# A change to a kernel

A Trainium2 kernel in raw Bass. Each change is traced through the code before it is run; then its result is given, and at the end why.

## The inputs

From the reference program:

~~~python
kernel_name = 'mk_adaln_ffn_d2_seqx_r8_380e8b'
~~~

The reference program's inputs, by name, type and shape:

~~~text
x: float32 [128, 32, 512]
cond_128: float32 [128, 128]
fside_S_0: float32 [32]
L0_cond_W0: float32 [128, 128]
L0_cond_b0: float32 [128]
L0_cond_W1: float32 [128, 128]
L0_cond_b1: float32 [128]
L0_cond_W2: float32 [128, 8]
L0_cond_b2: float32 [8]
L0_cond_weight: float32 [8, 32, 32, 1]
L0_cond_bias_k: float32 [8, 32]
L0_ffn_W_base: float32 [512, 512]
L0_ffn_b_base: float32 [512]
L0_ffn_lora_A: float32 [16, 8, 512]
L0_ffn_lora_B: float32 [16, 512, 8]
L0_ffn_router_W: float32 [16, 512]
L0_ffn_router_b: float32 [16]
L0_ffn_domain_prior: float32 [16]
L0_ffn_active: int32 [4]
L1_cond_weight: float32 [32, 8, 9]
L1_cond_c_weight: float32 [32, 128]
L1_ffn_base_W: float32 [512, 512]
L1_ffn_gate_W: float32 [28, 512]
L1_ffn_lora_A: float32 [28, 8, 512]
L1_ffn_lora_B: float32 [28, 512, 8]
~~~

## The kernel

This version passes the check below. Parts that the changes do not touch are left out, as marked.

~~~python
import numpy as np
import concourse.bass as bass
from concourse import mybir
from contextlib import ExitStack
P = 128
BATCH, CH, D = 128, 32, 512
BT = P // CH
NT = BATCH // BT
HC = D // P
NPH, NQ = 4, D // 4
GROUPS, GC, TAPS = 4, 8, 9
CG = BT * GROUPS
WIN = 12
KIM = WIN * GC
NQP = NQ + 2
E0, ACT0, R = 16, 4, 8
L0N = ACT0 * R
Z0N = L0N + ACT0
E1 = 28
L1N = E1 * R
H1N = L1N + E1
HB = L1N // 2
K1 = HB + 1
K0 = 3 * L0N + 5
MK = 8
SCALING = 2.0
EPS = 1e-12
UNROLL, LAG = 4, 2
C_COND, C_W0, C_W1, C_W2, C_B2, C_B0, C_B1, C_FS, C_CW = 0, 128, 256, 384, 392, 400, 401, 402, 403
C_END = C_CW + CH
class Tile:
# ... lines 32 to 35 left out
    def n(self):
        return self.c if self.i is None else self.i * UNROLL + self.c
    def mod(self, m):
        return self.c % m
    def over(self, m):
        return self.c // m if self.i is None else self.i * (UNROLL // m) + self.c // m
    def live(self):
        return self.i is not None or 0 <= self.c < NT
def steps(engine, step, first, last, loop_from, loops):
    for c in range(first, loop_from):
        step(Tile(None, c))
    with engine.Fori(0, loops) as i:
        for u in range(UNROLL):
            step(Tile(i, loop_from + u))
    for c in range(loop_from + loops * UNROLL, last + 1):
        step(Tile(None, c))
def build(nc, x, pack, kw, experts, router, active, b_base, w0, w1, a1, b1, wc, out):
# ... lines 53 to 57 left out
    with ctx:
        def sb(name, shape, dt=f32):
            return ctx.enter_context(nc.sbuf_tensor(name, shape, dt))
        def pb(name):
            return ctx.enter_context(nc.psum_tensor(name, [P, 512], f32))
        def sem(name):
            return ctx.enter_context(nc.semaphore(name))
        scratch = nc.dram_tensor("x1_scratch", (NT, P, NPH, NQP), f32, kind="Internal").ap()
        pack_sb = sb("pack_sb", [P, C_END])
        kw_sb = sb("kw_sb", [BT * MK, CH + 1, P])
        exp_sb = sb("exp_sb", [P, 2, D])
# ... lines 69 to 90 stand in the diff
        pick_bias = sb("pick_bias", [1, K0])
        pick_rs1 = sb("pick_rs1", [P, K1], f32r)
        minus_lo_row = sb("minus_lo_row", [P, 1])
        iota_slot = sb("iota_slot", [P, ACT0, R], i32)
# ... lines 95 to 98 left out
        sel = sb("sel", [P, K0])
        sel_r = sb("sel_r", [E0, ACT0])
        mask_c = sb("mask_c", [P, BT])
        mask_t = sb("mask_t", [P, NT])
        m1 = sb("m1", [P, BATCH])
        m2 = sb("m2", [P, BATCH])
        am = sb("am", [P, MK])
# ... lines 106 to 110 left out
        att_m = sb("att_m", [P, BT, MK])
        att_t = sb("att_t", [BT * MK, NT])
        beta0 = sb("beta0", [P, NT])
        beta1 = sb("beta1", [P, NT])
        beta5 = sb("beta5", [P, NT, 5])
        rs0 = sb("rs0", [P, Z0N])
        vcol = sb("vcol", [E0, 1])
        vcol2 = sb("vcol2", [E0, 1])
        vmat = sb("vmat", [E0, P])
        vrow = sb("vrow", [P, ACT0])
# ... lines 121 to 130 stand in the diff
        z0_sum = sb("z0_sum", [P, 1])
        z0_rec = sb("z0_rec", [P, 1])
        alpha = sb("alpha", [P, ACT0])
        g0 = sb("g0", [P, L0N])
        g0s = sb("g0s", [P, K0])
# ... lines 136 to 141 stand in the diff
        top = sb("top", [P, 8])
        top_i = sb("top_i", [P, 8], u32)
# ... lines 144 to 151 left out
        gate = sb("gate", [P, E1])
        g1 = sb("g1", [P, 2, K1])
# ... lines 154 to 161 stand in the diff
        x_loaded = [sem(f"x_loaded{n}") for n in range(4)]
        x1_stored = [sem(f"x1_stored{n}") for n in range(4)]
        win_loaded = [sem(f"win_loaded{n}") for n in range(2)]
        y_stored = [sem(f"y_stored{n}") for n in range(2)]
        zeroed_id, ident_done, ones_done, picks_zeroed = sem("zeroed_id"), sem("ident_done"), sem("ones_done"), sem("picks_zeroed")
        picks_done, iotas_done, mix_zeroed, x1_padded = sem("picks_done"), sem("iotas_done"), sem("mix_zeroed"), sem("x1_padded")
        g1_padded, lomask_0, lomask_1, lomask_2, lomask_done = sem("g1_padded"), sem("lomask_0"), sem("lomask_1"), sem("lomask_2"), sem("lomask_done")
        masks_done, u1_mm, m1_done = sem("masks_done"), sem("u1_mm"), sem("m1_done")
        u2_mm, m2_done = sem("u2_mm"), sem("m2_done")
# ... lines 171 to 180 stand in the diff
        rs0_mm, rs0_done, vlog_done, vcol2_done, vmat_done = sem("rs0_mm"), sem("rs0_done"), sem("vlog_done"), sem("vcol2_done"), sem("vmat_done")
        vrow_mm, vrow_done, z_mul_done, z_add_done = sem("vrow_mm"), sem("vrow_done"), sem("z_mul_done"), sem("z_add_done")
# ... lines 183 to 195 stand in the diff
        g1_tr, g1t_hi_done, g1t_lo_done = sem("g1_tr"), sem("g1t_hi_done"), sem("g1t_lo_done")
# ... lines 197 to 215 stand in the diff
            sp.dma_start(act_sb[:], active).then_inc(ld_act, 16)
            sp.dma_start(kw_sb[:], kw.rearrange("k (o p) -> k o p", p=P)).then_inc(ld_kw, 16)
# ... lines 218 to 240 stand in the diff
                if (s + -3).live():
                    v = s + -3
                    after(sp, y_done, v)
                    sp.dma_start(out_v[v.n()], y_sb[:, v.mod(2), :]).then_inc(y_stored[v.mod(2)], 16)
                if s.live():
                    after(sp, x1_done, s)
                    sp.dma_start(scratch[s.n()], x1[:, s.mod(4)]).then_inc(x1_stored[s.mod(4)], 16)
# ... lines 248 to 251 left out
        def _(pool):
# ... lines 253 to 259 left out
            pool.memset(minus_lo_row[:], 0.0).then_inc(lomask_0, 1)
            pool.wait_ge(lomask_0, 1)
            pool.memset(minus_lo_row[2 * L0N:3 * L0N], -1.0).then_inc(lomask_1, 1)
            pool.wait_ge(lomask_1, 1)
            pool.affine_select(out=minus_lo_row[:], in_=minus_lo_row[:], compare_op=ALU.not_equal, fill=-1.0,
                               base=-(3 * L0N + 2), pattern=[[0, 1]], channel_multiplier=1).then_inc(lomask_2, 1)
# ... lines 266 to 282 stand in the diff
                    after(pool, g0_tr, s, -1)
                    pool.tensor_copy(g0s[:, 3 * L0N:K0], beta5[:, s.n(), :]).then_inc(g0_beta_done, 1)
                if (s + -LAG).live():
                    v = s + -LAG
                    if v.i is None and v.c == 0:
# ... lines 288 to 294 stand in the diff
            act.wait_ge(u1_mm, 1)
            nc.scalar.activation(m1[:], p_c0[:, 0:P], ACT.Gelu, bias=pack_sb[:, C_B0:C_B0 + 1]).then_inc(m1_done, 1)
            act.wait_ge(u2_mm, 1)
            nc.scalar.activation(m2[:], p_c0[:, 0:P], ACT.Gelu, bias=pack_sb[:, C_B1:C_B1 + 1]).then_inc(m2_done, 1)
            act.wait_ge(eps_done, 1)
# ... lines 300 to 352 stand in the diff
                                         accum_out=t_sum[:]).then_inc(t_exp_done, 1)
            steps(act, step, -1, NT + 2, 3, 7)
        @block.vector
        def _(dve):
# ... lines 357 to 374 left out
            V.tensor_tensor(sel_r[:], iota_row[:], act_sb[0:E0, :], ALU.is_equal).then_inc(sel_r_done, 1)
            dve.wait_ge(act8_done, 1)
            dve.wait_ge(sel_zeroed, 1)
            for n in range(3):
                V.tensor_tensor(sel[:, n * L0N:(n + 1) * L0N].rearrange("p (s r) -> p s r", r=R), iota_slot[:],
                                act8[:].unsqueeze(2).to_broadcast([P, ACT0, R]), ALU.is_equal).then_inc(sel_done, 1)
# ... lines 381 to 391 stand in the diff
            V.tensor_scalar(att[:], am_exp[:], am_rec[:], None, ALU.mult).then_inc(att_done, 1)
            dve.wait_ge(att_done, 1)
            dve.wait_ge(masks_done, 2)
# ... lines 395 to 417 stand in the diff
            dve.wait_ge(beta5_hi, 1)
            V.tensor_tensor(beta5[:, :, 1], beta0[:], beta5[:, :, 0], ALU.subtract).then_inc(beta5_lo, 1)
# ... lines 420 to 422 left out
            dve.wait_ge(vlog_done, 1)
            V.tensor_tensor(vmat[:, 0:1], vcol[:], rt_sb[:, D:D + 1], ALU.add).then_inc(vcol2_done, 1)
# ... lines 425 to 433 stand in the diff
            dve.wait_ge(z_mul_done, 1)
            dve.wait_ge(vrow_done, 1)
            V.tensor_tensor(z_add[:, :, L0N:Z0N], z_add[:, :, L0N:Z0N],
# ... lines 437 to 450 stand in the diff
                    V.reciprocal(z0_rec[:], z0_sum[:]).then_inc(z0_rec_done, 1)
# ... lines 452 to 454 left out
                    V.tensor_tensor(g0[:].rearrange("p (s r) -> p s r", r=R), z0[:, 0:L0N].rearrange("p (s r) -> p s r", r=R),
                                    alpha[:].unsqueeze(2).to_broadcast([P, ACT0, R]), ALU.mult).then_inc(g0_done, 1)
                    after(dve, g0_done, s)
                    after(dve, g0_tr, s, -1)
                    V.tensor_copy(g0s[:, 0:3 * L0N].rearrange("p (a n) -> p a n", n=L0N)[:, 0:3:2, :].bitcast(f32r),
# ... lines 460 to 478 stand in the diff
                    after_dma(dve, y_stored, v, -2)
                    V.tensor_tensor(y_sb[:, v.mod(2), :].rearrange("p (q f) -> p f q", f=NPH),
                                    p_y1[:].rearrange("p (f q) -> p f q", f=NPH), x1[:, v.mod(4), :, 1:1 + NQ],
                                    ALU.add).then_inc(y_done, 1)
# ... lines 483 to 502 stand in the diff
                    if v.i is None and v.c == 0:
                        dve.wait_ge(rs1_done, 1)
                        dve.wait_ge(beta1_done, BT)
# ... lines 506 to 537 left out
            steps(dve, step, -1, NT + 2, 3, 7)
# ... lines 539 to 559 stand in the diff
            pe.wait_ge(ld_rt, 16)
            for c in range(HC):
                mm(p_h1[:, c * Z0N:c * Z0N + L0N], exp_sb[:, 0, c * P:(c + 1) * P], sel[:, 0:L0N], start=True, stop=True)
# ... lines 563 to 681 stand in the diff
def lay_out(i):
    f = np.float32
    pack = np.zeros((P, C_END), f)
# ... lines 685 to 691 left out
    pack[:, C_FS] = np.tile(i["fside_S_0"], BT)
# ... lines 693 to 697 left out
    experts = np.stack([i["L0_ffn_lora_A"].reshape(P, D),
                        by_phase(i["L0_ffn_lora_B"].transpose(0, 2, 1).reshape(P, D))], 1)
    router = np.concatenate([i["L0_ffn_router_W"], i["L0_ffn_router_b"][:, None], i["L0_ffn_domain_prior"][:, None]], 1)
    w0 = by_phase(i["L0_ffn_W_base"].T).reshape(HC, P, D).transpose(1, 0, 2)
# ... lines 702 to 713 stand in the diff
        "router": c(router), "active": c(np.broadcast_to(i["L0_ffn_active"], (P, ACT0))),
        "b_base": c(by_phase(i["L0_ffn_b_base"])[None, :]), "w0": c(w0.reshape(P, -1)), "w1": c(w1), "a1": c(a1),
        "b1": c(b1.reshape(HB, -1)), "wc": c(wc.reshape(KIM, -1)),
# ... lines 717 to 728 left out
~~~

## The check

Each version is built for the chip and then run in the instruction-level simulator with its race detector on. The run must end, and the outputs must be finite and agree with the reference within bounds. A version can fail by a data race, a semaphore race, a deadlock, NaN or inf, wrong values, a read of memory that it has not written, or a refusal by the build. The simulator fills memory that was never written with NaN and refuses most reads of bytes that still belong to an earlier tile.

## Change 1, to the kernel above

~~~diff
--- before.py
+++ after.py
@@ -69,22 +69,22 @@
         rt_sb = sb("rt_sb", [E0, D + 2])
         act_sb = sb("act_sb", [P, ACT0], i32)
         bb_sb = sb("bb_sb", [1, D])
-        w_sb = sb("w_sb", [P, 2, HC, D])
+        w0_sb = sb("w0_sb", [P, HC, D])
+        w1_sb = sb("w1_sb", [P, HC, D])
         a1_sb = sb("a1_sb", [P, HC, H1N])
         b1_sb = sb("b1_sb", [HB, 2, D])
         wc_sb = sb("wc_sb", [KIM, GROUPS, NPH * GC])
-        w_hi = sb("w_hi", [P, 2, HC, D], f32r)
-        w_lo = sb("w_lo", [P, 2, HC, D], f32r)
-        a0_hi = sb("a0_hi", [P, HC, Z0N], f32r)
-        a0_lo = sb("a0_lo", [P, HC, Z0N], f32r)
+        w0_hi = sb("w0_hi", [P, HC, Z0N + D], f32r)
+        w0_lo = sb("w0_lo", [P, HC, Z0N + D], f32r)
+        w1_hi = sb("w1_hi", [P, HC, D], f32r)
+        w1_lo = sb("w1_lo", [P, HC, D], f32r)
         a1_hi = sb("a1_hi", [P, HC, H1N], f32r)
         a1_lo = sb("a1_lo", [P, HC, H1N], f32r)
         b0_round = sb("b0_round", [K0, D], f32r)
         b0_stack = sb("b0_stack", [K0, D], f32r)
         b1_hi = sb("b1_hi", [K1, 2, D], f32r)
         b1_lo = sb("b1_lo", [K1, 2, D], f32r)
-        mix_hi = sb("mix_hi", [P, NT, P], f32r)
-        mix_lo = sb("mix_lo", [P, NT, P], f32r)
+        mix = sb("mix", [P, NT, P])
         ident = sb("ident", [P, P])
         ones_r = sb("ones_r", [P, P], f32r)
         pick_rs0 = sb("pick_rs0", [P, K0], f32r)
@@ -121,10 +121,8 @@
         z_add = sb("z_add", [P, NT, Z0N])
         rs1 = sb("rs1", [P, H1N])
         x_sb = sb("x_sb", [P, 4, D])
-        x_hi = sb("x_hi", [P, 2, D], f32r)
-        x_lo = sb("x_lo", [P, 2, D], f32r)
-        c0_hi = sb("c0_hi", [P, D], f32r)
-        c0_lo = sb("c0_lo", [P, D], f32r)
+        c0_hi = sb("c0_hi", [P, 2, D], f32r)
+        c0_lo = sb("c0_lo", [P, 2, D], f32r)
         z0 = sb("z0", [P, Z0N])
         z0_nmax = sb("z0_nmax", [P, 1])
         z0_exp = sb("z0_exp", [P, ACT0])
@@ -136,6 +134,7 @@
         g0t = sb("g0t", [K0, P], f32r)
         x1 = sb("x1", [P, 4, NPH, NQP])
         win = sb("win", [KIM, 2, CG, NQ])
+        cv = sb("cv", [P, D])
         c1_hi = sb("c1_hi", [P, NPH, P], f32r)
         c1_lo = sb("c1_lo", [P, NPH, P], f32r)
         h1 = sb("h1", [P, H1N])
@@ -154,8 +153,12 @@
         g1t_hi = sb("g1t_hi", [K1, 2, P], f32r)
         g1t_lo = sb("g1t_lo", [K1, 2, P], f32r)
         y_sb = sb("y_sb", [P, 2, D])
-        p_c0, p_y0, p_z0, p_g0 = pb("p_c0"), pb("p_y0"), pb("p_z0"), pb("p_g0")
-        p_c1, p_y1, p_h1, p_g1 = pb("p_c1"), pb("p_y1"), pb("p_h1"), pb("p_g1")
+        p_c0, p_y0a, p_y0b, p_g = pb("p_c0"), pb("p_y0a"), pb("p_y0b"), pb("p_g")
+        p_cv, p_c1, p_h1, p_y1 = pb("p_cv"), pb("p_c1"), pb("p_h1"), pb("p_y1")
+        p_g1t = p_g[0:K1, 0:2 * P].rearrange("p (a n) -> p a n", a=2)
+        p_g0t = p_g[0:K0, 2 * P:3 * P]
+        NY = D // 2
+        p_y0 = (p_y0a[:, Z0N:Z0N + NY], p_y0b[:, 0:NY])
         ld_pack, ld_kw, ld_exp, ld_rt = sem("ld_pack"), sem("ld_kw"), sem("ld_exp"), sem("ld_rt")
         ld_act, ld_bb, ld_w0, ld_w1 = sem("ld_act"), sem("ld_bb"), sem("ld_w0"), sem("ld_w1")
         ld_a1, ld_b1, ld_wc = sem("ld_a1"), sem("ld_b1"), sem("ld_wc")
@@ -171,10 +174,11 @@
         am_mm, am_done, am_max_done, am_exp_done = sem("am_mm"), sem("am_done"), sem("am_max_done"), sem("am_exp_done")
         am_rec_done, att_done, att_m_done, att_t_mm, att_t_done = sem("am_rec_done"), sem("att_done"), sem("att_m_done"), sem("att_t_mm"), sem("att_t_done")
         beta1_mm, beta1_done, beta0_mm, beta0_done = sem("beta1_mm"), sem("beta1_done"), sem("beta0_mm"), sem("beta0_done")
-        mix_mm, mix_hi_done, mix_lo_done = sem("mix_mm"), sem("mix_hi_done"), sem("mix_lo_done")
+        mix_mm, mix_a_done, mix_b_done = sem("mix_mm"), sem("mix_a_done"), sem("mix_b_done")
         iota_e_done, act8_done, sel_zeroed, sel_done, sel_r_done = sem("iota_e_done"), sem("act8_done"), sem("sel_zeroed"), sem("sel_done"), sem("sel_r_done")
         a0_mm, a0_hi_done, a0_lo_done = sem("a0_mm"), sem("a0_hi_done"), sem("a0_lo_done")
-        w_hi_done, w_lo_done = sem("w_hi_done"), sem("w_lo_done")
+        w0_hi_done, w0_lo_done = sem("w0_hi_done"), sem("w0_lo_done")
+        w1_hi_done, w1_lo_done = sem("w1_hi_done"), sem("w1_lo_done")
         a1_hi_done, a1_lo_done = sem("a1_hi_done"), sem("a1_lo_done")
         b0_mm, b0_round_done, b0_done = sem("b0_mm"), sem("b0_round_done"), sem("b0_done")
         b1_mm, b1_hi_done, b1_lo_done = sem("b1_mm"), sem("b1_hi_done"), sem("b1_lo_done")
@@ -183,13 +187,13 @@
         rs1_mm, rs1_done = sem("rs1_mm"), sem("rs1_done")
         beta5_ones, beta5_hi, beta5_lo, beta5_done = sem("beta5_ones"), sem("beta5_hi"), sem("beta5_lo"), sem("beta5_done")
         eps_done = sem("eps_done")
-        x_hi_done, x_lo_done = sem("x_hi_done"), sem("x_lo_done")
+        cv_mm, cv_done = sem("cv_mm"), sem("cv_done")
         c0_mm, c0_hi_done, c0_lo_done = sem("c0_mm"), sem("c0_hi_done"), sem("c0_lo_done")
         z0_mm, z0_done, z0_nmax_done, z0_exp_done = sem("z0_mm"), sem("z0_done"), sem("z0_nmax_done"), sem("z0_exp_done")
         z0_rec_done, alpha_done, g0_done, g0_hi_done = sem("z0_rec_done"), sem("alpha_done"), sem("g0_done"), sem("g0_hi_done")
         g0_lo_done, g0_beta_done = sem("g0_lo_done"), sem("g0_beta_done")
         g0_tr, g0t_done, y0_mm, x1_done = sem("g0_tr"), sem("g0t_done"), sem("y0_mm"), sem("x1_done")
-        c1_mm, c1_hi_done, c1_lo_done = sem("c1_mm"), sem("c1_hi_done"), sem("c1_lo_done")
+        c1_tr, c1_hi_done, c1_lo_done = sem("c1_tr"), sem("c1_hi_done"), sem("c1_lo_done")
         h1_mm, logits_done, h1_done, top_done, top_i_done, ntop_done = sem("h1_mm"), sem("logits_done"), sem("h1_done"), sem("top_done"), sem("top_i_done"), sem("ntop_done")
         top_f_done, t_exp_done, t_rec_done, prob_done = sem("top_f_done"), sem("t_exp_done"), sem("t_rec_done"), sem("prob_done")
         gate_a_done, gate_b_done, gate_done, g1_done, g1_beta_done = sem("gate_a_done"), sem("gate_b_done"), sem("gate_done"), sem("g1_done"), sem("g1_beta_done")
@@ -197,19 +201,17 @@
         y1_mm, y_done = sem("y1_mm"), sem("y_done")
         x_v = x.rearrange("(t b) c h -> t (b c) h", b=BT)
         out_v = out.rearrange("(t b) c h -> t (b c) h", b=BT)
-        scr_w = scratch
+        windows = scratch.rearrange("t (a i) f q -> t (i f) a q", i=GC)
         block = ctx.enter_context(nc.Block())
         def after(eng, semaphore, tile, ahead=0):
             t = tile + ahead
-            if t.i is None and t.c < 0:
-                return
-            eng.wait_ge(semaphore, t.n() + 1)
+            if t.live():
+                eng.wait_ge(semaphore, t.n() + 1)
         def after_dma(eng, semaphores, tile, ahead=0, count=16):
             t = tile + ahead
-            if t.i is None and t.c < 0:
-                return
-            m = len(semaphores)
-            eng.wait_ge(semaphores[t.mod(m)], (t.over(m) + 1) * count)
+            if t.live():
+                m = len(semaphores)
+                eng.wait_ge(semaphores[t.mod(m)], (t.over(m) + 1) * count)
         @block.sync
         def _(sp):
             sp.dma_start(pack_sb[:], pack).then_inc(ld_pack, 16)
@@ -218,23 +220,21 @@
             sp.dma_start(x_sb[:, 0, :], x_v[0]).then_inc(x_loaded[0], 16)
             sp.dma_start(exp_sb[:], experts.rearrange("p (a d) -> p a d", a=2)).then_inc(ld_exp, 16)
             sp.dma_start(rt_sb[:], router).then_inc(ld_rt, 16)
-            sp.dma_start(w_sb[:, 0], w0.rearrange("p (c d) -> p c d", c=HC)).then_inc(ld_w0, 16)
+            sp.dma_start(w0_sb[:], w0.rearrange("p (c d) -> p c d", c=HC)).then_inc(ld_w0, 16)
             sp.dma_start(bb_sb[:], b_base).then_inc(ld_bb, 16)
             sp.dma_start(x_sb[:, 1, :], x_v[1]).then_inc(x_loaded[1], 16)
             sp.dma_start(a1_sb[:], a1.rearrange("p (c n) -> p c n", c=HC)).then_inc(ld_a1, 16)
-            sp.dma_start(w_sb[:, 1], w1.rearrange("p (c d) -> p c d", c=HC)).then_inc(ld_w1, 16)
+            sp.dma_start(w1_sb[:], w1.rearrange("p (c d) -> p c d", c=HC)).then_inc(ld_w1, 16)
             sp.dma_start(wc_sb[:], wc.rearrange("k (g n) -> k g n", g=GROUPS)).then_inc(ld_wc, 16)
             sp.dma_start(b1_sb[:], b1.rearrange("p (a d) -> p a d", a=2)).then_inc(ld_b1, 16)
             def step(s):
                 if (s + -1).live():
                     v = s + -1
                     after_dma(sp, x1_stored, v)
-                    after(sp, c1_mm, v, -2)
-                    sv = scratch[v.n()].rearrange("(cg i) f q -> i f cg q", i=GC)
-                    for j in range(3):
-                        for f in range(NPH):
-                            r0 = (j * NPH + f) * GC
-                            sp.dma_start(win[r0:r0 + GC, v.mod(2)], sv[:, f, :, j:j + NQ]).then_inc(win_loaded[v.mod(2)], 16)
+                    after(sp, cv_mm, v, -2)
+                    for j in range(WIN // NPH):
+                        rows = slice(j * NPH * GC, (j + 1) * NPH * GC)
+                        sp.dma_start(win[rows, v.mod(2)], windows[v.n()][:, :, j:j + NQ]).then_inc(win_loaded[v.mod(2)], 16)
                 if (s + 2).live() and (s.i is not None or s.c >= 0):
                     after(sp, x1_done, s, -2)
                     sp.dma_start(x_sb[:, (s + 2).mod(4), :], x_v[(s + 2).n()]).then_inc(x_loaded[(s + 2).mod(4)], 16)
@@ -266,17 +266,11 @@
             pool.wait_ge(lomask_2, 1)
             pool.affine_select(out=minus_lo_row[:], in_=minus_lo_row[:], compare_op=ALU.not_equal, fill=-1.0,
                                base=-(3 * L0N + 4), pattern=[[0, 1]], channel_multiplier=1).then_inc(lomask_done, 1)
-            pool.memset(mix_hi[:].bitcast(f32), 0.0).then_inc(mix_zeroed, 1)
-            pool.memset(mix_lo[:].bitcast(f32), 0.0).then_inc(mix_zeroed, 1)
+            pool.memset(mix[:], 0.0).then_inc(mix_zeroed, 1)
             pool.memset(g1[:, 0, HB:K1], 0.0).then_inc(g1_padded, 1)
             for f in range(2):
                 pool.memset(x1[:, :, :, f * (NQP - 1):f * (NQP - 1) + 1], 0.0).then_inc(x1_padded, 1)
             def step(s):
-                if (s + 1).live():
-                    t = s + 1
-                    after(pool, x_hi_done, t)
-                    pool.tensor_tensor(x_lo[:, t.mod(2), :], x_sb[:, t.mod(4), :],
-                                       x_hi[:, t.mod(2), :].bitcast(f32), ALU.subtract).then_inc(x_lo_done, 1)
                 if s.live():
                     if s.i is None and s.c == 0:
                         pool.wait_ge(beta5_done, 1)
@@ -288,7 +282,7 @@
                         pool.wait_ge(beta1_done, BT)
                     after(pool, g1_tr, v, -1)
                     pool.tensor_copy(g1[:, 1, HB:K1], beta1[:, bass.ds(v.n(), 1)]).then_inc(g1_beta_done, 1)
-            steps(pool, step, -1, NT + 1, 3, 7)
+            steps(pool, step, 0, NT + 1, 3, 7)
         @block.scalar
         def _(act):
             act.wait_ge(ld_pack, 16)
@@ -300,53 +294,49 @@
             nc.scalar.activation(vcol[:], vcol2[:], ACT.Ln).then_inc(vlog_done, 1)
             act.wait_ge(am_max_done, 1)
             nc.scalar.activation(am_exp[:], am[:], ACT.Exp, bias=am_max[:], accum_out=am_sum[:]).then_inc(am_exp_done, 1)
-            act.wait_ge(x_loaded[0], 16)
-            nc.scalar.copy(x_hi[:, 0, :], x_sb[:, 0, :]).then_inc(x_hi_done, 1)
             act.wait_ge(ld_w0, 16)
-            nc.scalar.copy(w_hi[:, 0], w_sb[:, 0]).then_inc(w_hi_done, 1)
+            nc.scalar.copy(w0_hi[:, :, Z0N:Z0N + D], w0_sb[:]).then_inc(w0_hi_done, 1)
             act.wait_ge(a0_mm, 1)
-            nc.scalar.copy(a0_hi[:], p_h1[:, 0:HC * Z0N].rearrange("p (c n) -> p c n", c=HC)).then_inc(a0_hi_done, 1)
+            nc.scalar.copy(w0_hi[:, :, 0:Z0N], p_h1[:, 0:HC * Z0N].rearrange("p (c n) -> p c n", c=HC)).then_inc(a0_hi_done, 1)
             act.wait_ge(mix_mm, 1)
-            act.wait_ge(mix_zeroed, 2)
+            act.wait_ge(mix_zeroed, 1)
             for b in range(BT):
-                for h, bank in enumerate((p_c1, p_y1)):
-                    rows = slice(b * CH, (b + 1) * CH)
-                    nc.scalar.copy(mix_hi[rows, :, b * CH + 16 * h:b * CH + 16 * h + 16],
-                                   bank[rows, :].rearrange("p (o t) -> p t o", t=NT)).then_inc(mix_hi_done, 1)
+                rows = slice(b * CH, (b + 1) * CH)
+                nc.scalar.copy(mix[rows, :, b * CH:b * CH + CH // 2],
+                               p_cv[rows, :].rearrange("p (o t) -> p t o", t=NT)).then_inc(mix_a_done, 1)
             act.wait_ge(b0_mm, 1)
-            nc.scalar.copy(b0_round[:], p_y0[0:K0, :]).then_inc(b0_round_done, 1)
+            nc.scalar.copy(b0_round[:], p_y1[0:K0, :]).then_inc(b0_round_done, 1)
             def step(s):
-                if (s + 1).live() and (s.i is not None or s.c >= 0):
-                    t = s + 1
-                    after_dma(act, x_loaded, t)
-                    after(act, c0_mm, t, -2)
-                    nc.scalar.copy(x_hi[:, t.mod(2), :], x_sb[:, t.mod(4), :]).then_inc(x_hi_done, 1)
                 if s.live():
                     after(act, z0_nmax_done, s)
                     nc.scalar.activation(z0_exp[:], z0[:, L0N:Z0N], ACT.Exp, bias=z0_nmax[:],
                                          accum_out=z0_sum[:]).then_inc(z0_exp_done, 1)
+                if (s + -LAG).live():
+                    after(act, cv_mm, s, -LAG)
+                    nc.scalar.copy(cv[:], p_cv[:]).then_inc(cv_done, 1)
+                if (s + 1).live():
+                    t = s + 1
+                    after(act, c0_mm, t)
+                    nc.scalar.copy(c0_hi[:, t.mod(2), :], p_c0[:]).then_inc(c0_hi_done, 1)
+                if s.live():
+                    after(act, g0_tr, s)
+                    nc.scalar.copy(g0t[:], p_g0t).then_inc(g0t_done, 1)
                 if (s + -3).live():
                     after(act, g1_tr, s, -3)
-                    nc.scalar.copy(g1t_hi[:], p_g1[0:K1, 0:2 * P].rearrange("p (a n) -> p a n", a=2)).then_inc(g1t_hi_done, 1)
-                if (s + -LAG).live():
-                    after(act, c1_mm, s, -LAG)
+                    nc.scalar.copy(g1t_hi[:], p_g1t).then_inc(g1t_hi_done, 1)
+                if (s + -LAG).live():
+                    after(act, c1_tr, s, -LAG)
                     nc.scalar.copy(c1_hi[:].rearrange("p r (a o) -> p a r o", o=GC),
                                    p_c1[:].rearrange("p (a r o) -> p a r o", r=NPH, o=GC)).then_inc(c1_hi_done, 1)
-                if s.live():
-                    after(act, g0_tr, s)
-                    nc.scalar.copy(g0t[:], p_g0[0:K0, 0:P]).then_inc(g0t_done, 1)
-                if (s + 1).live():
-                    after(act, c0_mm, s, 1)
-                    nc.scalar.copy(c0_hi[:], p_c0[:]).then_inc(c0_hi_done, 1)
                 if s.i is None and s.c == 0:
                     act.wait_ge(ld_a1, 16)
                     nc.scalar.copy(a1_hi[:], a1_sb[:]).then_inc(a1_hi_done, 1)
                     act.wait_ge(ld_w1, 16)
-                    nc.scalar.copy(w_hi[:, 1], w_sb[:, 1]).then_inc(w_hi_done, 1)
+                    nc.scalar.copy(w1_hi[:], w1_sb[:]).then_inc(w1_hi_done, 1)
                 if s.i is None and s.c == 1:
                     for a in range(2):
                         act.wait_ge(b1_mm, a + 1)
-                        nc.scalar.copy(b1_hi[:, a, :], (p_g1, p_h1)[a][0:K1, :]).then_inc(b1_hi_done, 1)
+                        nc.scalar.copy(b1_hi[:, a, :], (p_cv, p_h1)[a][0:K1, :]).then_inc(b1_hi_done, 1)
                 if (s + -LAG).live():
                     after(act, ntop_done, s, -LAG)
                     nc.scalar.activation(t_exp[:], top[:, 0:2], ACT.Exp, bias=ntop[:],
@@ -381,11 +371,11 @@
             dve.wait_ge(ld_rt, 16)
             V.tensor_scalar(vcol2[:], rt_sb[:, D + 1:D + 2], EPS, None, ALU.add).then_inc(eps_done, 1)
             dve.wait_ge(am_mm, 1)
-            V.tensor_tensor(am[:], p_z0[:, 0:MK], pack_sb[:, C_B2:C_B2 + MK], ALU.add).then_inc(am_done, 1)
+            V.tensor_tensor(am[:], p_g[:, 0:MK], pack_sb[:, C_B2:C_B2 + MK], ALU.add).then_inc(am_done, 1)
             dve.wait_ge(am_done, 1)
             V.tensor_reduce(am_max[:], am[:], X, ALU.max, negate=True).then_inc(am_max_done, 1)
             dve.wait_ge(beta1_mm, 1)
-            V.tensor_scalar(beta1[:], p_g0[:, 0:NT], pack_sb[:, C_FS:C_FS + 1], None, ALU.add).then_inc(beta1_done, BT)
+            V.tensor_scalar(beta1[:], p_c1[:, 0:NT], pack_sb[:, C_FS:C_FS + 1], None, ALU.add).then_inc(beta1_done, BT)
             dve.wait_ge(am_exp_done, 1)
             V.reciprocal(am_rec[:], am_sum[:]).then_inc(am_rec_done, 1)
             dve.wait_ge(am_rec_done, 1)
@@ -395,23 +385,21 @@
             V.tensor_tensor(att_m[:], att[:].unsqueeze(1).to_broadcast([P, BT, MK]),
                             mask_c[:].unsqueeze(2).to_broadcast([P, BT, MK]), ALU.mult).then_inc(att_m_done, 1)
             dve.wait_ge(att_t_mm, 1)
-            V.tensor_copy(att_t[:], p_z0[0:BT * MK, 0:NT]).then_inc(att_t_done, 1)
+            V.tensor_copy(att_t[:], p_g[0:BT * MK, 0:NT]).then_inc(att_t_done, 1)
             dve.wait_ge(a0_hi_done, 1)
-            V.tensor_tensor(a0_lo[:], p_h1[:, 0:HC * Z0N].rearrange("p (c n) -> p c n", c=HC), a0_hi[:].bitcast(f32),
-                            ALU.subtract).then_inc(a0_lo_done, 1)
-            dve.wait_ge(w_hi_done, 1)
-            V.tensor_tensor(w_lo[:, 0], w_sb[:, 0], w_hi[:, 0].bitcast(f32), ALU.subtract).then_inc(w_lo_done, 1)
+            V.tensor_tensor(w0_lo[:, :, 0:Z0N], p_h1[:, 0:HC * Z0N].rearrange("p (c n) -> p c n", c=HC),
+                            w0_hi[:, :, 0:Z0N].bitcast(f32), ALU.subtract).then_inc(a0_lo_done, 1)
+            dve.wait_ge(w0_hi_done, 1)
+            V.tensor_tensor(w0_lo[:, :, Z0N:Z0N + D], w0_sb[:], w0_hi[:, :, Z0N:Z0N + D].bitcast(f32),
+                            ALU.subtract).then_inc(w0_lo_done, 1)
+            dve.wait_ge(mix_mm, 1)
+            dve.wait_ge(mix_zeroed, 1)
+            for b in range(BT):
+                rows = slice(b * CH, (b + 1) * CH)
+                V.tensor_copy(mix[rows, :, b * CH + CH // 2:(b + 1) * CH],
+                              p_y0b[rows, :].rearrange("p (o t) -> p t o", t=NT)).then_inc(mix_b_done, 1)
             dve.wait_ge(beta0_mm, 1)
-            V.tensor_copy(beta0[:], p_g0[:, 0:NT]).then_inc(beta0_done, 1)
-            n = 0
-            for b in range(BT):
-                for h, bank in enumerate((p_c1, p_y1)):
-                    n += 1
-                    dve.wait_ge(mix_hi_done, n)
-                    rows = slice(b * CH, (b + 1) * CH)
-                    cols = slice(b * CH + 16 * h, b * CH + 16 * h + 16)
-                    V.tensor_tensor(mix_lo[rows, :, cols], bank[rows, :].rearrange("p (o t) -> p t o", t=NT),
-                                    mix_hi[rows, :, cols].bitcast(f32), ALU.subtract).then_inc(mix_lo_done, 1)
+            V.tensor_copy(beta0[:], p_c1[:, 0:NT]).then_inc(beta0_done, 1)
             V.memset(beta5[:, :, 3:5], 1.0).then_inc(beta5_ones, 1)
             dve.wait_ge(beta0_done, 1)
             V.tensor_copy(beta5[:, :, 0].bitcast(f32r), beta0[:]).then_inc(beta5_hi, 1)
@@ -425,9 +413,9 @@
             dve.wait_ge(vcol2_done, 1)
             V.tensor_copy(vmat[:, 1:P], vmat[:, 0:1].to_broadcast([E0, P - 1])).then_inc(vmat_done, 1)
             dve.wait_ge(rs0_mm, 1)
-            V.tensor_copy(rs0[:], p_g1[:, 0:Z0N]).then_inc(rs0_done, 1)
+            V.tensor_copy(rs0[:], p_h1[:, 0:Z0N]).then_inc(rs0_done, 1)
             dve.wait_ge(vrow_mm, 1)
-            V.tensor_copy(vrow[:], p_g1[:, 64:64 + ACT0]).then_inc(vrow_done, 1)
+            V.tensor_copy(vrow[:], p_h1[:, 0:ACT0]).then_inc(vrow_done, 1)
             dve.wait_ge(rs0_done, 1)
             V.tensor_tensor(z_add[:], rs0[:].unsqueeze(1).to_broadcast([P, NT, Z0N]),
                             beta0[:].unsqueeze(2).to_broadcast([P, NT, Z0N]), ALU.mult).then_inc(z_mul_done, 1)
@@ -437,14 +425,14 @@
                             vrow[:].unsqueeze(1).to_broadcast([P, NT, ACT0]), ALU.add).then_inc(z_add_done, 1)
             dve.wait_ge(b0_round_done, 1)
             dve.wait_ge(lomask_done, 1)
-            V.scalar_tensor_tensor(b0_stack[:], b0_round[:].bitcast(f32), minus_lo_row[0:K0], p_y0[0:K0, :],
+            V.scalar_tensor_tensor(b0_stack[:], b0_round[:].bitcast(f32), minus_lo_row[0:K0], p_y1[0:K0, :],
                                    ALU.mult, ALU.add).then_inc(b0_done, 1)
             def step(s):
                 if s.live():
                     after(dve, z0_mm, s)
                     if s.i is None and s.c == 0:
                         dve.wait_ge(z_add_done, 1)
-                    V.tensor_tensor(z0[:], p_z0[:, 0:Z0N], z_add[:, s.n(), :], ALU.add).then_inc(z0_done, 1)
+                    V.tensor_tensor(z0[:], p_y0a[:, 0:Z0N], z_add[:, s.n(), :], ALU.add).then_inc(z0_done, 1)
                     after(dve, z0_done, s)
                     V.tensor_reduce(z0_nmax[:], z0[:, L0N:Z0N], X, ALU.max, negate=True).then_inc(z0_nmax_done, 1)
                     after(dve, z0_exp_done, s)
@@ -460,19 +448,20 @@
                                   g0[:].unsqueeze(1).to_broadcast([P, 2, L0N])).then_inc(g0_hi_done, 1)
                     after(dve, g0_hi_done, s)
                     V.tensor_tensor(g0s[:, L0N:2 * L0N], g0[:], g0s[:, 0:L0N], ALU.subtract).then_inc(g0_lo_done, 1)
+                if (s + 1).live():
+                    t = s + 1
+                    after(dve, c0_hi_done, t)
+                    V.tensor_tensor(c0_lo[:, t.mod(2), :], p_c0[:], c0_hi[:, t.mod(2), :].bitcast(f32),
+                                    ALU.subtract).then_inc(c0_lo_done, 1)
                 if (s + -3).live():
                     after(dve, g1t_hi_done, s, -3)
-                    V.tensor_tensor(g1t_lo[:], p_g1[0:K1, 0:2 * P].rearrange("p (a n) -> p a n", a=2),
-                                    g1t_hi[:].bitcast(f32), ALU.subtract).then_inc(g1t_lo_done, 1)
+                    V.tensor_tensor(g1t_lo[:], p_g1t, g1t_hi[:].bitcast(f32), ALU.subtract).then_inc(g1t_lo_done, 1)
                 if (s + -LAG).live():
                     after(dve, c1_hi_done, s, -LAG)
                     V.tensor_tensor(c1_lo[:].rearrange("p r (a o) -> p a r o", o=GC),
                                     p_c1[:].rearrange("p (a r o) -> p a r o", r=NPH, o=GC),
                                     c1_hi[:].bitcast(f32).rearrange("p r (a o) -> p a r o", o=GC),
                                     ALU.subtract).then_inc(c1_lo_done, 1)
-                if (s + 1).live():
-                    after(dve, c0_hi_done, s, 1)
-                    V.tensor_tensor(c0_lo[:], p_c0[:], c0_hi[:].bitcast(f32), ALU.subtract).then_inc(c0_lo_done, 1)
                 if (s + -3).live():
                     v = s + -3
                     after(dve, y1_mm, v)
@@ -483,20 +472,23 @@
                 if s.live():
                     after(dve, y0_mm, s)
                     after_dma(dve, x1_stored, s, -4)
-                    V.tensor_tensor(x1[:, s.mod(4), :, 1:1 + NQ], p_y0[:].rearrange("p (f q) -> p f q", f=NPH),
-                                    x_sb[:, s.mod(4), :].rearrange("p (q f) -> p f q", f=NPH), ALU.add).then_inc(x1_done, 1)
+                    for n in range(2):
+                        phases = slice(n * NPH // 2, (n + 1) * NPH // 2)
+                        last = V.tensor_tensor(x1[:, s.mod(4), phases, 1:1 + NQ], p_y0[n].rearrange("p (f q) -> p f q", q=NQ),
+                                               x_sb[:, s.mod(4), :].rearrange("p (q f) -> p f q", f=NPH)[:, phases, :], ALU.add)
+                    last.then_inc(x1_done, 1)
                 if s.i is None and s.c == 0:
                     dve.wait_ge(a1_hi_done, 1)
                     V.tensor_tensor(a1_lo[:], a1_sb[:], a1_hi[:].bitcast(f32), ALU.subtract).then_inc(a1_lo_done, 1)
-                    dve.wait_ge(w_hi_done, 2)
-                    V.tensor_tensor(w_lo[:, 1], w_sb[:, 1], w_hi[:, 1].bitcast(f32), ALU.subtract).then_inc(w_lo_done, 1)
+                    dve.wait_ge(w1_hi_done, 1)
+                    V.tensor_tensor(w1_lo[:], w1_sb[:], w1_hi[:].bitcast(f32), ALU.subtract).then_inc(w1_lo_done, 1)
                 if s.i is None and s.c == 1:
                     for a in range(2):
                         dve.wait_ge(b1_hi_done, a + 1)
-                        V.tensor_tensor(b1_lo[:, a, :], (p_g1, p_h1)[a][0:K1, :], b1_hi[:, a, :].bitcast(f32),
+                        V.tensor_tensor(b1_lo[:, a, :], (p_cv, p_h1)[a][0:K1, :], b1_hi[:, a, :].bitcast(f32),
                                         ALU.subtract).then_inc(b1_lo_done, 1)
                     dve.wait_ge(rs1_mm, 1)
-                    V.tensor_copy(rs1[:], p_y1[:, 0:H1N]).then_inc(rs1_done, 1)
+                    V.tensor_copy(rs1[:], p_c1[:, 0:H1N]).then_inc(rs1_done, 1)
                 if (s + -LAG).live():
                     v = s + -LAG
                     after(dve, h1_mm, v)
@@ -539,21 +531,25 @@
         @block.tensor
         def _(pe):
             mm = nc.tensor.matmul
-            def split_mm(psum, lhs, rhs, start, stop):
-                mm(psum, lhs[0], rhs[0], start=start, stop=False)
-                mm(psum, lhs[0], rhs[1], start=False, stop=False)
-                return mm(psum, lhs[1], rhs[0], start=False, stop=stop)
+            def hi_passes(psum, operands, start):
+                for n, (lhs_hi, _, rhs_hi, rhs_lo) in enumerate(operands):
+                    mm(psum, lhs_hi, rhs_hi, start=start and n == 0, stop=False)
+                    mm(psum, lhs_hi, rhs_lo, start=False, stop=False)
+            def lo_passes(psum, operands, stop):
+                for n, (_, lhs_lo, rhs_hi, _) in enumerate(operands):
+                    last = mm(psum, lhs_lo, rhs_hi, start=False, stop=stop and n == len(operands) - 1)
+                return last
             pe.wait_ge(ld_pack, 16)
             cond = pack_sb[:, C_COND:C_COND + BATCH]
             mm(p_c0[:, 0:P], pack_sb[:, C_W0:C_W0 + P], cond, start=True, stop=True).then_inc(u1_mm, 1)
             for b in range(BT):
-                last = mm(p_g0[b * CH:(b + 1) * CH, 0:NT], pack_sb[:, C_CW:C_CW + CH],
+                last = mm(p_c1[b * CH:(b + 1) * CH, 0:NT], pack_sb[:, C_CW:C_CW + CH],
                           cond.rearrange("p (t b) -> p b t", b=BT)[:, b, :], start=True, stop=True)
             last.then_inc(beta1_mm, 1)
             pe.wait_ge(m1_done, 1)
             mm(p_c0[:, 0:P], pack_sb[:, C_W1:C_W1 + P], m1[:], start=True, stop=True).then_inc(u2_mm, 1)
             pe.wait_ge(m2_done, 1)
-            mm(p_z0[:, 0:MK], m2[:], pack_sb[:, C_W2:C_W2 + MK], start=True, stop=True).then_inc(am_mm, 1)
+            mm(p_g[:, 0:MK], m2[:], pack_sb[:, C_W2:C_W2 + MK], start=True, stop=True).then_inc(am_mm, 1)
             pe.wait_ge(sel_done, 3)
             pe.wait_ge(sel_r_done, 1)
             pe.wait_ge(ld_exp, 16)
@@ -563,119 +559,127 @@
                 last = mm(p_h1[:, c * Z0N + L0N:(c + 1) * Z0N], rt_sb[:, c * P:(c + 1) * P], sel_r[:], start=True, stop=True)
             last.then_inc(a0_mm, 1)
             pe.wait_ge(att_m_done, 1)
-            mm(p_z0[0:BT * MK, 0:NT], att_m[:].rearrange("p b k -> p (b k)"), mask_t[:], start=True, stop=True).then_inc(att_t_mm, 1)
+            mm(p_g[0:BT * MK, 0:NT], att_m[:].rearrange("p b k -> p (b k)"), mask_t[:], start=True, stop=True).then_inc(att_t_mm, 1)
             pe.wait_ge(att_t_done, 1)
             pe.wait_ge(ld_kw, 16)
             for o in range(CH):
-                bank = (p_c1, p_y1)[o // 16]
+                bank = (p_cv, p_y0b)[o // 16]
                 last = mm(bank[:, (o % 16) * NT:(o % 16 + 1) * NT], kw_sb[:, o, :], att_t[:], start=True, stop=True)
             last.then_inc(mix_mm, 1)
             pe.wait_ge(beta1_done, BT)
-            mm(p_g0[:, 0:NT], kw_sb[:, CH, :], att_t[:], start=True, stop=True).then_inc(beta0_mm, 1)
+            mm(p_c1[:, 0:NT], kw_sb[:, CH, :], att_t[:], start=True, stop=True).then_inc(beta0_mm, 1)
             pe.wait_ge(a0_lo_done, 1)
             pe.wait_ge(ones_done, 1)
             for c in range(HC):
-                for h, half in enumerate((a0_hi, a0_lo)):
-                    last = mm(p_g1[:, 0:Z0N], ones_r[:], half[:, c, :], start=(c + h == 0), stop=(c == HC - 1 and h == 1))
+                for h, half in enumerate((w0_hi, w0_lo)):
+                    last = mm(p_h1[:, 0:Z0N], ones_r[:], half[:, c, 0:Z0N], start=(c + h == 0), stop=(c == HC - 1 and h == 1))
             last.then_inc(rs0_mm, 1)
             pe.wait_ge(rs0_done, 1)
             pe.wait_ge(vmat_done, 1)
-            mm(p_g1[:, 64:64 + ACT0], vmat[:], sel_r[:], start=True, stop=True).then_inc(vrow_mm, 1)
-            pe.wait_ge(w_lo_done, 1)
+            mm(p_h1[:, 0:ACT0], vmat[:], sel_r[:], start=True, stop=True).then_inc(vrow_mm, 1)
+            pe.wait_ge(w0_lo_done, 1)
             pe.wait_ge(picks_done, 3)
             pe.wait_ge(ld_bb, 16)
-            mm(p_y0[0:K0, :], sel[:], exp_sb[:, 1, :], start=True, stop=False)
+            mm(p_y1[0:K0, :], sel[:], exp_sb[:, 1, :], start=True, stop=False)
             for c in range(HC):
-                mm(p_y0[0:K0, :], pick_rs0[:], w_hi[:, 0, c, :], start=False, stop=False)
-                mm(p_y0[0:K0, :], pick_rs0[:], w_lo[:, 0, c, :], start=False, stop=False)
-            mm(p_y0[0:K0, :], pick_bias[:], bb_sb[:], start=False, stop=True).then_inc(b0_mm, 1)
-            pe.wait_ge(mix_lo_done, 2 * BT)
+                mm(p_y1[0:K0, :], pick_rs0[:], w0_hi[:, c, Z0N:Z0N + D], start=False, stop=False)
+                mm(p_y1[0:K0, :], pick_rs0[:], w0_lo[:, c, Z0N:Z0N + D], start=False, stop=False)
+            mm(p_y1[0:K0, :], pick_bias[:], bb_sb[:], start=False, stop=True).then_inc(b0_mm, 1)
+            pe.wait_ge(mix_a_done, BT)
+            pe.wait_ge(mix_b_done, BT)
             def step(s):
+                c0_pairs = [(c0_hi[:, s.mod(2), c * P:(c + 1) * P], c0_lo[:, s.mod(2), c * P:(c + 1) * P]) for c in range(HC)]
                 if s.live():
                     after(pe, c0_lo_done, s)
-                    after(pe, z0_done, s, -1)
+                    after(pe, x1_done, s, -1)
+                    first = [(*c0_pairs[c], w0_hi[:, c, 0:Z0N + NY], w0_lo[:, c, 0:Z0N + NY]) for c in range(HC)]
+                    hi_passes(p_y0a[:, 0:Z0N + NY], first, True)
+                    lo_passes(p_y0a[:, 0:Z0N + NY], first, True).then_inc(z0_mm, 1)
+                if (s + -LAG).live():
+                    v = s + -LAG
+                    after_dma(pe, win_loaded, v, 0, 16 * (WIN // NPH))
+                    after(pe, cv_done, v, -1)
+                    if v.i is None and v.c == 0:
+                        pe.wait_ge(ld_wc, 16)
+                        pe.wait_ge(b1_hi_done, 2)
+                        pe.wait_ge(b1_lo_done, 2)
+                    for g in range(GROUPS):
+                        last = mm(p_cv[g * CH:(g + 1) * CH, :], wc_sb[:, g, :],
+                                  win[:, v.mod(2)].rearrange("p (b g) q -> p g b q", g=GROUPS)[:, g], start=True, stop=True)
+                    last.then_inc(cv_mm, 1)
+                if (s + 1).live():
+                    t = s + 1
+                    after_dma(pe, x_loaded, t)
+                    after(pe, c0_lo_done, s)
                     for c in range(HC):
                         cols = slice(c * P, (c + 1) * P)
-                        last = split_mm(p_z0[:, 0:Z0N], (c0_hi[:, cols], c0_lo[:, cols]), (a0_hi[:, c, :], a0_lo[:, c, :]),
-                                        c == 0, c == HC - 1)
-                    last.then_inc(z0_mm, 1)
-                    if s.i is None and s.c == 0:
-                        pe.wait_ge(b0_done, 1)
-                    after(pe, x1_done, s, -1)
-                    for c in range(HC):
-                        cols = slice(c * P, (c + 1) * P)
-                        split_mm(p_y0[:], (c0_hi[:, cols], c0_lo[:, cols]), (w_hi[:, 0, c, :], w_lo[:, 0, c, :]), c == 0, False)
+                        last = mm(p_c0[:, cols], x_sb[:, t.mod(4), cols], mix[:, t.n(), :], start=True, stop=True)
+                    last.then_inc(c0_mm, 1)
+                if (s + -LAG).live():
+                    v = s + -LAG
+                    after(pe, cv_done, v)
+                    after(pe, c1_lo_done, v, -1)
+                    if v.i is None and v.c == 0:
+                        pe.wait_ge(rs1_done, 1)
+                    for b in range(BT):
+                        cols = slice(b * P, (b + 1) * P)
+                        last = nc.tensor.transpose(p_c1[:, cols], cv[:, cols], ident[:])
+                    last.then_inc(c1_tr, 1)
                 if (s + -3).live():
                     v = s + -3
                     after(pe, g1_done, v)
                     after(pe, g1_beta_done, v)
                     after(pe, g1t_lo_done, v, -1)
+                    after(pe, g0t_done, s, -1)
                     if v.i is None and v.c == 0:
                         pe.wait_ge(g1_padded, 1)
-                        pe.wait_ge(b1_lo_done, 2)
                     for a in range(2):
-                        last = nc.tensor.transpose(p_g1[0:K1, a * P:(a + 1) * P], g1[:, a, :], ident[:])
+                        last = nc.tensor.transpose(p_g1t[:, a, :], g1[:, a, :], ident[:])
                     last.then_inc(g1_tr, 1)
-                if (s + -LAG).live():
-                    v = s + -LAG
-                    after_dma(pe, win_loaded, v, 0, 16 * WIN)
-                    after(pe, c1_lo_done, v, -1)
-                    if v.i is None and v.c == 0:
-                        pe.wait_ge(ld_wc, 16)
-                    for a in range(CG):
-                        last = mm(p_c1[:, a * CH:(a + 1) * CH], win[:, v.mod(2), a, :], wc_sb[:, a % GROUPS, :],
-                                  start=True, stop=True)
-                    last.then_inc(c1_mm, 1)
                 if s.live():
                     after(pe, g0_lo_done, s)
                     after(pe, g0_beta_done, s)
                     after(pe, g0t_done, s, -1)
-                    nc.tensor.transpose(p_g0[0:K0, 0:P], g0s[:], ident[:]).then_inc(g0_tr, 1)
-                if (s + 1).live():
-                    t = s + 1
-                    after(pe, x_lo_done, t)
-                    after(pe, c0_lo_done, s)
-                    for c in range(HC):
-                        cols = slice(c * P, (c + 1) * P)
-                        last = split_mm(p_c0[:, cols], (x_hi[:, t.mod(2), cols], x_lo[:, t.mod(2), cols]),
-                                        (mix_hi[:, t.n(), :], mix_lo[:, t.n(), :]), True, True)
-                    last.then_inc(c0_mm, 1)
+                    nc.tensor.transpose(p_g0t, g0s[:], ident[:]).then_inc(g0_tr, 1)
+                    other = [(*c0_pairs[c], w0_hi[:, c, Z0N + NY:Z0N + D], w0_lo[:, c, Z0N + NY:Z0N + D]) for c in range(HC)]
+                    hi_passes(p_y0[1], other, True)
+                    lo_passes(p_y0[1], other, False)
                 if (s + -3).live():
+                    ranks = [(g1t_hi[:, a, :], g1t_lo[:, a, :], b1_hi[:, a, :], b1_lo[:, a, :]) for a in range(2)]
+                    after(pe, g1t_hi_done, s, -3)
+                    hi_passes(p_y1[:], ranks, False)
                     after(pe, g1t_lo_done, s, -3)
-                    for a in range(2):
-                        last = split_mm(p_y1[:], (g1t_hi[:, a, :], g1t_lo[:, a, :]), (b1_hi[:, a, :], b1_lo[:, a, :]),
-                                        False, a == 1)
-                    last.then_inc(y1_mm, 1)
+                    lo_passes(p_y1[:], ranks, True).then_inc(y1_mm, 1)
                 if s.live():
                     after(pe, g0t_done, s)
-                    mm(p_y0[:], g0t[:], b0_stack[:], start=False, stop=True).then_inc(y0_mm, 1)
+                    mm(p_y0[0], g0t[:], b0_stack[:, 0:NY], start=False, stop=True, skip_group_check=True)
+                    last = mm(p_y0[1], g0t[:], b0_stack[:, NY:D], start=False, stop=True)
+                    last.then_inc(y0_mm, 1)
                 if s.i is None and s.c == 0:
                     pe.wait_ge(ld_b1, 16)
-                    mm(p_g1[0:K1, :], ident[0:HB, 0:K1], b1_sb[:, 0, :], start=True, stop=True).then_inc(b1_mm, 1)
+                    mm(p_cv[0:K1, :], ident[0:HB, 0:K1], b1_sb[:, 0, :], start=True, stop=True).then_inc(b1_mm, 1)
                     mm(p_h1[0:K1, :], ident[0:HB, 0:K1], b1_sb[:, 1, :], start=True, stop=False)
-                    pe.wait_ge(w_lo_done, 2)
+                    pe.wait_ge(w1_lo_done, 1)
                     for c in range(HC):
-                        mm(p_h1[0:K1, :], pick_rs1[:], w_hi[:, 1, c, :], start=False, stop=False)
-                        last = mm(p_h1[0:K1, :], pick_rs1[:], w_lo[:, 1, c, :], start=False, stop=(c == HC - 1))
+                        mm(p_h1[0:K1, :], pick_rs1[:], w1_hi[:, c, :], start=False, stop=False)
+                        last = mm(p_h1[0:K1, :], pick_rs1[:], w1_lo[:, c, :], start=False, stop=(c == HC - 1))
                     last.then_inc(b1_mm, 1)
                     for c in range(HC):
-                        mm(p_y1[:, 0:H1N], ones_r[:], a1_hi[:, c, :], start=(c == 0), stop=False)
-                        last = mm(p_y1[:, 0:H1N], ones_r[:], a1_lo[:, c, :], start=False, stop=(c == HC - 1))
+                        mm(p_c1[:, 0:H1N], ones_r[:], a1_hi[:, c, :], start=(c == 0), stop=False)
+                        last = mm(p_c1[:, 0:H1N], ones_r[:], a1_lo[:, c, :], start=False, stop=(c == HC - 1))
                     last.then_inc(rs1_mm, 1)
                 if (s + -LAG).live():
                     v = s + -LAG
+                    lows = [(c1_hi[:, c, :], c1_lo[:, c, :], a1_hi[:, c, :], a1_lo[:, c, :]) for c in range(HC)]
+                    full = [(c1_hi[:, c, :], c1_lo[:, c, :], w1_hi[:, c, :], w1_lo[:, c, :]) for c in range(HC)]
+                    after(pe, c1_hi_done, v)
+                    after(pe, h1_done, v, -1)
+                    hi_passes(p_h1[:, 0:H1N], lows, True)
                     after(pe, c1_lo_done, v)
-                    after(pe, h1_done, v, -1)
-                    if v.i is None and v.c == 0:
-                        pe.wait_ge(b1_lo_done, 2)
-                        pe.wait_ge(rs1_done, 1)
-                    for c in range(HC):
-                        last = split_mm(p_h1[:, 0:H1N], (c1_hi[:, c, :], c1_lo[:, c, :]), (a1_hi[:, c, :], a1_lo[:, c, :]),
-                                        c == 0, c == HC - 1)
-                    last.then_inc(h1_mm, 1)
+                    lo_passes(p_h1[:, 0:H1N], lows, True).then_inc(h1_mm, 1)
                     after(pe, y_done, v, -1)
-                    for c in range(HC):
-                        split_mm(p_y1[:], (c1_hi[:, c, :], c1_lo[:, c, :]), (w_hi[:, 1, c, :], w_lo[:, 1, c, :]), c == 0, False)
+                    hi_passes(p_y1[:], full, True)
+                    lo_passes(p_y1[:], full, False)
             steps(pe, step, -1, NT + 2, 3, 7)
 def by_phase(a):
     return np.ascontiguousarray(a.reshape(*a.shape[:-1], NQ, NPH).swapaxes(-1, -2)).reshape(a.shape)
@@ -702,12 +706,12 @@
     w1 = by_phase(i["L1_ffn_base_W"].T).reshape(NQ, NPH * D)
     a1 = np.concatenate([i["L1_ffn_lora_A"].reshape(L1N, D), i["L1_ffn_gate_W"]], 0).T.reshape(NQ, NPH * H1N)
     b1 = by_phase(i["L1_ffn_lora_B"].transpose(0, 2, 1).reshape(L1N, D)).reshape(2, HB, D).transpose(1, 0, 2)
-    wc = np.zeros((WIN, GC, GROUPS, NPH, GC), f)
+    wc = np.zeros((WIN // NPH, GC, NPH, GROUPS, NPH, GC), f)
     w = i["L1_cond_weight"].reshape(GROUPS, GC, GC, TAPS)
     for s in range(WIN):
         for r in range(NPH):
             if 0 <= s - r < TAPS:
-                wc[s, :, :, r, :] = w[:, :, :, s - r].transpose(2, 0, 1)
+                wc[s // NPH, :, s % NPH, :, r, :] = w[:, :, :, s - r].transpose(2, 0, 1)
     c = np.ascontiguousarray
     return {
         "x": c(i["x"]), "pack": pack, "kw": c(kw.reshape(BT * MK, -1)), "experts": c(experts.reshape(P, -1)),
~~~

### Trace

1. Hunks in order.
   - SBUF: `w_sb` splits into `w0_sb`/`w1_sb`. `a0` folds into `w0_hi`/`w0_lo` `[P, HC, 36+512]`. `mix_hi`/`mix_lo` become one fp32 `mix`, `x_hi`/`x_lo` go, `c0_hi`/`c0_lo` get two slots, `cv` is new.
   - PSUM: eight banks `p_c0, p_y0a, p_y0b, p_g, p_cv, p_c1, p_h1, p_y1`. `p_g` holds g1t in columns 0:256 and g0t in 256:384.
   - Semaphores: `cv_mm/cv_done`, `c1_tr`, `mix_a/mix_b_done`, `w0_*`, `w1_*`. `after` now tests `live()`.
   - SP: three window DMAs per tile through `windows`. Pool: `x_lo` gone, start at 0.
   - ACT, DVE: setup moved to other banks, steps reordered, x1 in two parts.
   - PE: hi and lo passes, z0 fused with half of y0, convolution as matmul plus transpose.
   - Host: `wc` row order.

2. Constants. NT=32, Z0N=36, NY=256, H1N=252, K0=101, K1=113, CG=16, KIM=96. `Z0N+NY`=292 fits 512 columns. Eight banks of 2 KiB fill PSUM exactly. SBUF shrinks: mix −16 KiB, x_hi/x_lo −8 KiB, c0 +4 KiB, cv +2 KiB.

3. Does the window layout match? `scratch.rearrange("t (a i) f q -> t (i f) a q")`: i has stride 4·NQP and f has NQP, so (i f) is one stride, 32 rows. The slice is [32,16,128], as is `win[rows, v.mod(2)]`. Row = 32j+4i+f. On the host `wc[s // NPH, :, s % NPH, :, r, :]` has axes (i, G, o), and `transpose(2,0,1)` gives (in, G, out). Rows 3·8·4=96 agree, with s=4j+f. The destination's partitions come from dim 0 only.

4. Window counts: three DMAs of 16, and `16 * (WIN // NPH)`=48 per tile. Tile 0 waits for 48 on semaphore 0, tile 2 for 96, tile 30 for 768. Can tile 2's increments meet tile 0's wait? SP issues tile 2 only after `cv_mm` of tile 0, and that matmul waited for 48.

5. Convolution. `mm(p_cv[g*CH:(g+1)*CH, :], wc_sb[:, g, :], win...[:, g])`: K=96, M=32, N=4·128=512 in one bank, with output starts 0/32/64/96. a = b·4+g, so `(b g)` picks the right groups. The four groups lie in separate quadrants, so each start clears only its own bits. cv row = 32g+8r+o, column = 128b+q. Transposing block b puts column 128b+32g+8r+o in `p_c1`, exactly `(a r o)` with a=4b+g. The moving operand is 3-D against a 2-D output of equal size; the Trainium skill does not say whether the builder compares ranks, so a small doubt remains.

6. cv reuse. ACT overwrites `cv` for v+1 after `cv_mm`(v+1), issued behind the transposes of v; matmuls complete in program order on PE. `p_cv` is rewritten after `cv_done`(v-1), `p_c1` after `c1_lo_done`(v-1).

7. z0 with y0 in `p_y0a`. The first matmul starts over 0:292 and clears the bank; eleven more accumulate. DVE reads 0:36 after `z0_mm`. PE's next write there is `mm(p_y0[0], g0t...)` behind `g0t_done`(s), which follows g0_tr, g0_lo and that DVE read. Bits of 36:292 are still set, so start=False adds; `skip_group_check` covers the stopped group. The next start waits for `x1_done`(s-1). `p_y0b` starts its own group behind the same wait, and columns 292:548 of w0 are its correct half.

8. Does sharing `p_g` collide? Step s=3: PE waits g1t_lo(-1) (asks for 0, met at once), `g0t_done`(2), then transposes g1(0); then g0(3) follows. ACT waits `g0_tr`(3) before g0t and only afterwards reads g1t. DVE reads g1t after `g1t_hi_done`. Thus no engine reads g1t until the step's last PE write there. At s=4 PE waits `g1t_lo_done`(0) and `g0t_done`(3). At s=32 to 34 only g1 remains, with the same wait. The reordering on ACT is what makes this hold.

9. Setup banks.
   - `p_h1`: a0, rs0 after `a0_lo_done`, vrow after `rs0_done`; b1 half at step 0 after g0 work that follows vrow on DVE; lows at s=2 after `b1_lo_done` 2.
   - `p_cv`: mix half read by ACT, `mix_a_done` 4, then b1, then `b1_hi/lo_done` 2 before cv_mm(0).
   - `p_y0b`: read by DVE, `mix_b_done` 4.
   - `p_c1`: beta1, `beta1_done`, beta0, rs1, then `rs1_done` before c1_tr(0).
   - `p_y1`: b0, read by ACT then DVE, next written at s=2.
   ACT and DVE never read one bank together here.

10. The removed `pe.wait_ge(b0_done, 1)`: is `b0_stack` written before use? The reader waits for `g0t_done`(0), reached through DVE's g0_lo. `b0_stack` is an earlier DVE instruction; the VectorE queue is strict FIFO per the Trainium skill's PSUM page, and several waited-on DVE instructions lie between, so a later completion stands for it. The same holds for x1's first part, where only `last` increments; both are on DVE, and the SP store waits for the second. This is the least explicit ordering in the version.

11. c0 double slot. `c0_hi[(s+1)%2]` is overwritten after `c0_mm`(s+1), issued behind every step s-1 read. `p_c0` waits `c0_lo_done`(s). x_sb: slot s-2 is reloaded after `x1_done`(s-2), which follows y0_mm and hence the PE reads of x. g1t_hi, c1_hi and g0t are likewise overwritten behind PE increments following their reads.

12. Deadlock, step s. PE z0 needs c0_lo(s) and x1(s-1), both earlier. cv needs windows of s-2, stored two steps back. ACT: z0_exp, cv, c0_hi, g0t, g1t_hi, c1_hi. PE: z0, cv, c0, c1_tr, g1_tr, g0_tr; c1_tr needs only cv_done, and g1 comes from DVE's step s-1. DVE: g0, c0_lo, g1t_lo, c1_lo, y, x1. y1 needs g1t_lo; y0 needs g0t; x1 follows. h1 needs c1_lo, full needs y_done(s-3), earlier in the same DVE step. Step 0: w1_lo follows x1(0), whose y0_mm precedes PE's wait. Setup: a0_mm precedes att_t; vmat precedes vrow; no cycle.

13. Ends. Step -1 makes c0(0) only; `s.mod(2)` there is 1, unused. Pool from 0 to 33 covers v=31. At s=31, t=32 is not live, and the new `after` skips non-live tiles only.

14. Mix numerics: x and mix are now plain fp32, no less accurate than three f32r passes. ACT fills columns 32b..+16, DVE the rest, both behind `mix_zeroed` 1; PE waits for both counts.

15. Nothing found fails. The riskiest new access is the g0 transpose into `p_g` beside g1t; it is closed by `after(act, g0_tr, s)` ahead of g1t_hi and by `after(pe, g1t_lo_done, v, -1)`. Residual doubts are the dropped b0_done wait and the 3-D moving operand. The forecast is a pass.

Verdict before the run: it passes the check (chance of passing: 80 in 100).

### Result

The version passed the check.

## Why change 1 passed

A near version deadlocked:

~~~text
DeadlockException: Deadlock detected!
simulate(): machine quiescent with 29 timeline(s) still parked — deadlock:
  core 0 I-1149: parked on SemWait { wait: SyncWait { sync_type: semaphore, id: 231, ant_name: Some("g1t_hi_done"), wait_mode: sem_ge_imm, wait_value: Some(31), wait_reg: None }, receive_overhead_ns: 7 }
  core 0 I-2049: parked on SemWait { wait: SyncWait { sync_type: semaphore, id: 209, ant_name: Some("g0t_done"), wait_mode: sem_ge_imm, wait_value: Some(33), wait_reg: None }, receive_overhead_ns: 29 }
[cut]
~~~

From that version to this one:

~~~diff
--- before.py
+++ after.py
@@ -206,13 +206,11 @@
         def after(eng, semaphore, tile, ahead=0):
             t = tile + ahead
-            if t.i is None and t.c < 0:
-                return
-            eng.wait_ge(semaphore, t.n() + 1)
+            if t.live():
+                eng.wait_ge(semaphore, t.n() + 1)
         def after_dma(eng, semaphores, tile, ahead=0, count=16):
             t = tile + ahead
-            if t.i is None and t.c < 0:
-                return
-            m = len(semaphores)
-            eng.wait_ge(semaphores[t.mod(m)], (t.over(m) + 1) * count)
+            if t.live():
+                m = len(semaphores)
+                eng.wait_ge(semaphores[t.mod(m)], (t.over(m) + 1) * count)
         @block.sync
         def _(sp):
~~~

The place most easily broken is the tail, where the tile three steps behind is still served after the current tile has run out. PE's g1 block, entered under `if (s + -3).live():`, contains `after(pe, g0t_done, s, -1)`. `NT` is 32, and ACT increments `g0t_done` only under `if s.live():`, so its final value is 32. At s=32 the wait asks for 32 and is met. At s=33 it would ask for 33, and at s=34 for 34; no increment exists for either.

`if t.live():` in `after` drops those two waits, since tiles 32 and 33 are not live. Both transposes into `p_g1t` are then free to run, because ACT finished g0t of tile 31 before.

The near version skipped only negative tiles. Its message shows I-2049 parked on `g0t_done` with wait_value 33, which is exactly s=33 on PE. I-1149 is parked on `g1t_hi_done` for 31: tile 30, whose `g1_tr` PE never issued. That instruction is likely DVE's wait before g1t_lo; the message names no engine. The deciding rule, that a wait beyond the last increment parks for ever, comes from the code's counts and the message.

On a chip. No chip run of this version is shown, and a pass in the simulator leaves that open.

The trace in hindsight. The forecast was right. Step 13 carries the outcome with "the new `after` skips non-live tiles only", but never applies it to `g0t_done`, the one place where it matters. Step 12's deadlock search traces a general step s and step 0, and leaves out s=33 and s=34.

Step 8 is false where it says "At s=32 to 34 only g1 remains, with the same wait": of the two waits it had just listed, `g0t_done` stands at s=32 only (value 32) and is dropped at 33 and 34; only `g1t_lo_done` stays, asking for 29, 30 and 31. Step 12 also overstates with "c1_tr needs only cv_done": that block waits on `c1_lo_done` of tile v-1 as well, and for tile 0 on `rs1_done`, though neither closes a cycle.

The pass settles, for the checker, the 3-D moving operand of step 5 and the removed `b0_done` wait of step 10. Both had been left as doubts.

To carry over. When a change adds a wait on the current tile's semaphore inside a block that serves an older tile, evaluate it in the drain steps after the last tile and compare the requested value with the semaphore's final count.
